# A change to a kernel

A Trainium2 kernel in raw Bass. Each change is traced through the code before it is run; then its result is given, and at the end why.

## The inputs

The reference program's inputs, by name, type and shape:

~~~text
L0_attn_inp: float32 [4, 2048, 512]
L0_attn_W_in: float32 [512, 2048]
L0_attn_conv_w: float32 [4, 1, 1024]
L0_attn_conv_b: float32 [1024]
L0_attn_W_x: float32 [1024, 32]
L0_attn_W_dt: float32 [1024, 1024]
L0_attn_b_dt: float32 [1024]
L0_attn_W_out: float32 [1024, 512]
L0_attn_A: float32 [1024, 16]
L0_attn_D: float32 [1024]
L0_ffn_W_r: float32 [512, 512]
L0_ffn_W_k: float32 [512, 512]
L0_ffn_W_v: float32 [512, 512]
L0_ffn_mu_r: float32 [512]
L0_ffn_mu_k: float32 [512]
~~~

## The kernel

This version passes the check below. Parts that the changes do not touch are left out, as marked.

~~~python
from contextlib import ExitStack
import concourse.bass as bass
from concourse import mybir
F32 = mybir.dt.float32
F32R = mybir.dt.float32r
ALU = mybir.AluOpType
ACT = mybir.ActivationFunctionType
P = 128
BATCH, SEQ, DM = 4, 2048, 512
DI, DS, KC = 1024, 16, 4
EPS = 1e-5
NB = DM // P
ND = DI // P
PAD_L, PAD_R = 1, 2
FT = 512
FJ = FT // P
FC = SEQ // FT
NX = FC
T = 256
TJ = T // P
TH = T + PAD_L + PAD_R
MC = SEQ // T
SG = 4
SD = 2
NG = DS // SG
NU = NG * ND
NC = 4
NX2 = 2
NH = 8
NM = 4
NL = 4
NA = 3
NP = 2
ROW = SEQ + PAD_L + PAD_R
def ffn_phase(nc, name, x_in, w_r, w_k, w_v, mu_r, mu_k, out, ahead, hT_pad=None):
# ... lines 36 to 38 left out
    with ExitStack() as ctx:
        def sb(n, shape, dt=F32):
            return ctx.enter_context(nc.sbuf_tensor(f"{name}_{n}", shape, dt))
        def sem(n):
            return ctx.enter_context(nc.semaphore(f"{name}_{n}"))
# ... lines 44 to 47 left out
        half = sb("half", [P, FJ])
# ... lines 49 to 76 left out
        ps_kr = [ctx.enter_context(nc.psum_tensor(f"{name}_ps_kr{n}", [P, 512], F32)) for n in range(2)]
        ps_v = [ctx.enter_context(nc.psum_tensor(f"{name}_ps_v{n}", [P, 512], F32)) for n in range(FJ)]
        ps_t = [ctx.enter_context(nc.psum_tensor(f"{name}_ps_t{n}", [P, 512], F32)) for n in range(2)]
# ... lines 80 to 126 left out
        W_ORDER = (1, 0, 2)
        def groups(nth, of=range(NB)):
            return [(NB * nth + o, W_ORDER[nth], o) for o in of]
        def over_chunks(eng, prologue, body):
            if prologue:
                prologue()
            for b in range(BATCH - 1):
                for c in range(FC):
                    body(b, c, FC * b + c, 0)
            for c in range(FC):
                body(BATCH - 1, c, FC * (BATCH - 1) + c, FC - c)
        def norms_before_2(i, left):
            return 2 * i + 3 - {1: 2, 2: 1}.get(left, 0)
        @block.sync
        def _(sp):
# ... lines 142 to 162 left out
            def body(b, c, i, left):
# ... lines 164 to 172 left out
                if not mixer and left == 1:
# ... lines 174 to 176 left out
                    return
                sp.wait_ge(*((s_xs, i + 1) if mixer else (s_x1, FJ * (i + 1))))
                sp.dma_start(out_v[i], x[c][:, :, :]).then_inc(s_out, 16)
                if left == 0:
# ... lines 181 to 191 left out
        def _(pool):
            nc.gpsimd.memset(ident[:, :], 0.0).then_inc(s_id, 1)
            nc.gpsimd.memset(half[:, :], -0.5).then_inc(s_id, 1)
            pool.wait_ge(s_id, 2)
            nc.gpsimd.affine_select(out=ident[:, :], in_=ident[:, :], compare_op=ALU.not_equal, fill=1.0,
# ... lines 197 to 200 left out
            def power(which, k):
                pool.wait_ge(s_ve, k + 1)
                nc.gpsimd.tensor_tensor(rstd[:, which], ve[:, which], half[:, :], ALU.pow).then_inc(s_rs, 1)
            def shift(i, slot):
                pool.wait_ge(s_tc, NB * (i + 1))
                pool.wait_ge(s_prev, i + 1)
                pool.wait_ge(s_xr, i)
                nc.gpsimd.tensor_tensor(dsh[:, :, :], xhT[:, slot, :, 1:FT + 1], xhT[:, slot, :, 0:FT],
                                        ALU.subtract).then_inc(s_dsh, 1)
            def first_shift():
                pool.wait_ge(s_prev, 1)
                for f in range(NB):
                    pool.wait_ge(s_tc, f + 1)
                    nc.gpsimd.tensor_tensor(dsh[:, f, :], xhT[:, 0, f, 1:FT + 1], xhT[:, 0, f, 0:FT],
                                            ALU.subtract).then_inc(s_dsh0, 1)
            def prologue():
                power(0, 0)
                first_shift()
                power(0, 1)
                shift(1, 1)
                power(0, 2)
            def body(b, c, i, left):
                if left == 0 or left > 2:
                    shift(i + 2, c % 2)
                if mixer:
                    power(1, norms_before_2(i, left))
                if left == 0 or left > 3:
                    power(0, norms_before_2(i, left) + 1 if mixer else i + 3)
            over_chunks(pool, prologue, body)
        @block.scalar
        def _(act):
            def copy_weights(nth, of=range(NB)):
                for g, n, o in groups(nth, of):
                    act.wait_ge(s_wt, g + 1)
                    nc.scalar.activation(w_hi[:, n, o, :], ps_t[o % 2][:, :], ACT.Copy).then_inc(s_wh, 1)
            def first_high_xk():
                for f in range(NB):
                    act.wait_ge(s_mk, f + 1)
                    nc.scalar.activation(xk_hi[:, f, :], mix[:, f, :], ACT.Copy).then_inc(s_hi0, 1)
            def copy_xhT(i, slot, seq_start):
                if not (isinstance(i, int) and i < 2):
                    act.wait_ge(s_xr, i - 1)
                if seq_start:
                    nc.scalar.activation(xhT[:, slot, :, 0], ident[:, 0:NB], ACT.Copy, scale=0.0).then_inc(s_prev, 1)
                else:
                    act.wait_ge(s_tc, NB * i)
                    nc.scalar.activation(xhT[:, slot, :, 0], xhT[:, 1 - slot, :, FT], ACT.Copy).then_inc(s_prev, 1)
                for f in range(NB):
                    act.wait_ge(s_t, NB * i + f + 1)
                    nc.scalar.activation(xhT[:, slot, f, 1:FT + 1], ps_t[f % 2][:, :], ACT.Copy).then_inc(s_tc, 1)
            def high_xk(i):
                if not (isinstance(i, int) and i == 0):
                    act.wait_ge(s_kr, 2 * NB * i - NB)
                act.wait_ge(s_mk, NB * (i + 1))
                nc.scalar.activation(xk_hi[:, :, :], mix[:, :, :], ACT.Copy).then_inc(s_hi, 1)
            def high_xr(i):
                if not (isinstance(i, int) and i == 0):
                    act.wait_ge(s_kr, 2 * NB * i)
                act.wait_ge(s_mr, NB * (i + 1))
                nc.scalar.activation(xr_hi[:, :, :], mix[:, :, :], ACT.Copy).then_inc(s_hi, 1)
            def copy_k(i, tiles=range(NB)):
                for d in tiles:
                    act.wait_ge(s_kr, 2 * NB * i + d + 1)
                    nc.scalar.activation(ka[:, d, :], ps_kr[d % 2][:, :], ACT.Relu).then_inc(s_kre, 1)
                    act.wait_ge(s_kre, 2 * NB * i + d + 1)
                    nc.scalar.activation(ka[:, d, :], ka[:, d, :], ACT.Square).then_inc(s_sq, 1)
                    act.wait_ge(s_sq, NB * i + d + 1)
                    nc.scalar.activation(ka_hi[:, d, :], ka[:, d, :], ACT.Copy).then_inc(s_relu, 1)
            def copy_r(i, tiles):
                if not (isinstance(i, int) and i == 0):
                    act.wait_ge(s_x1, FJ * i)
                for j in tiles:
                    act.wait_ge(s_kr, 2 * NB * i + NB + j + 1)
                    nc.scalar.activation(rt[:, j, :], ps_kr[j % 2][:, :], ACT.Tanh, scale=0.5).then_inc(s_kre, 1)
            def second_norm(i, c):
                act.wait_ge(s_nb, i + 1)
                for j in range(FJ):
                    nc.scalar.activation(h2[:, j, :], x[c][:, j, :], ACT.Identity, bias=shift2[:, j:j + 1],
                                         scale=rstd[:, 1, j:j + 1]).then_inc(s_h2, 1)
            def add_second_norm(i, c):
                for j in range(FJ):
                    ins = nc.scalar.activation(x[c][:, j, :], x[c][:, j, :], ACT.Identity, bias=shift2[:, j:j + 1],
                                               scale=gain2[:, j:j + 1])
                ins.then_inc(s_xs, 1)
            def copy_h2T(i, blocks):
                for f in blocks:
                    act.wait_ge(s_t2, NB * i + f + 1)
                    nc.scalar.activation(h2T[:, f, 0:FT], ps_t[f % 2][:, :], ACT.Copy).then_inc(s_t2c, 1)
            def prologue():
                act.wait_ge(s_id, 3)
                copy_weights(0)
                copy_xhT(0, 0, True)
                first_high_xk()
                copy_weights(1, range(2))
                copy_k(0, range(2))
                high_xr(0)
                copy_weights(1, range(2, NB))
                copy_k(0, range(2, NB))
                copy_weights(2)
                copy_xhT(1, 1, False)
                copy_r(0, range(2))
                high_xk(1)
                copy_r(0, range(2, FJ))
                high_xr(1)
# ... lines 305 to 328 left out
        def _(dve):
            V = nc.vector
            def moments(src, j):
                V.bn_stats(out=stats[:, j, :], in_=src[:, j, :]).then_inc(s_st, 1)
            def statistics(which, k):
                st = 2 * FJ * k
                dve.wait_ge(s_st, st + FJ)
                V.memset(mark[:, :], 0.0)
                for j in range(FJ):
                    V.bn_aggr(out=mv[:, which, j, :], in_=stats[:, j, :]).then_inc(s_st, 1)
                dve.wait_ge(s_st, st + 2 * FJ)
                V.tensor_scalar(ve[:, which], mv[:, which, :, 1], EPS, None, ALU.add).then_inc(s_ve, 1)
                dve.wait_ge(s_rs, k + 1)
            def norm(which, src, dst, k, done, before):
                for j in range(FJ):
                    moments(src, j)
                statistics(which, k)
                before()
                for j in range(FJ):
                    V.tensor_scalar(dst[:, j, :], src[:, j, :], mv[:, which, j, 0:1], rstd[:, which, j:j + 1],
                                    ALU.subtract, ALU.mult).then_inc(done, 1)
            def norm1(i, slot, k, nth):
                dve.wait_ge(s_x[slot], 16 * nth)
                def free():
                    if not (isinstance(i, int) and i == 0):
                        dve.wait_ge(s_t, NB * i)
                norm(0, x[slot], hx, k, s_hx, free)
# ... lines 356 to 369 left out
            def mixed_k(i, slot):
                mixed(i, slot, 1, xk_lo, xk_hi, s_mk, s_xk)
            def mixed_r(i, slot):
                mixed(i, slot, 0, xr_lo, xr_hi, s_mr, s_xr)
            def split_k(i):
                for d in range(NB):
                    dve.wait_ge(s_relu, NB * i + d + 1)
                    V.tensor_tensor(ka_lo[:, d, :], ka[:, d, :], ka_hi[:, d, :].bitcast(F32),
                                    ALU.subtract).then_inc(s_ka, 1)
            def centre(half):
                for c in range(2 * half, 2 * half + 2):
                    dve.wait_ge(s_mean, c + 1)
                    for f in range(NB):
                        w = ahead.w_in[:, f, 512 * c:512 * (c + 1)]
                        ins = V.tensor_tensor(w, w, ps_kr[c % 2][:, :], ALU.subtract)
                    ins.then_inc(s_cen, 1)
            def split_weights(nth, of=range(NB)):
                for g, n, o in groups(nth, of):
                    dve.wait_ge(s_wh, g + 1)
                    V.tensor_tensor(w_lo[:, n, o, :], ps_t[o % 2][:, :], w_hi[:, n, o, :].bitcast(F32),
                                    ALU.subtract).then_inc(s_wc, 1)
            def first_mixed_k():
                dve.wait_ge(s_mu, 2 * 16)
                for f in range(NB):
                    dve.wait_ge(s_dsh0, f + 1)
                    V.scalar_tensor_tensor(out=mix[:, f, :], in0=dsh[:, f, :], scalar=mu[:, 1, f:f + 1],
                                           in1=xhT[:, 0, f, 0:FT], op0=ALU.mult, op1=ALU.add).then_inc(s_mk, 1)
                for f in range(NB):
                    dve.wait_ge(s_hi0, f + 1)
                    ins = V.tensor_tensor(xk_lo[:, f, :], mix[:, f, :], xk_hi[:, f, :].bitcast(F32), ALU.subtract)
                ins.then_inc(s_xk, 1)
# ... lines 401 to 451 left out
        def _(pe):
            M = nc.tensor
            def turn_weights(nth, of=range(NB)):
                for g, n, c in groups(nth, of):
                    if c == 0:
                        pe.wait_ge(s_w[n], 16)
                    if c >= 2 or nth == 2:
                        pe.wait_ge(s_wc, g - 1)
                    elif nth == 1:
                        pe.wait_ge(s_tc, NB - 1 + c)
                    for o in range(NB):
                        ins = M.transpose(ps_t[c % 2][:, o * P:(o + 1) * P],
                                          w_nat[n][:, o, c * P:(c + 1) * P], ident[:, :])
                    ins.then_inc(s_wt, 1)
            def turn(i, src, ready, done, copied_before, blocks=range(NB)):
                pe.wait_ge(ready, FJ * (i + 1))
                for f in blocks:
                    copied_before(f)
                    for j in range(FJ):
                        ins = M.transpose(ps_t[f % 2][:, j * P:(j + 1) * P], src[:, j, f * P:(f + 1) * P], ident[:, :])
                    ins.then_inc(done, 1)
            def turn1(i):
                def bank(f):
                    if f >= 2:
                        pe.wait_ge(s_tc, NB * i + f - 1)
                    elif isinstance(i, int) and i < 2:
                        pe.wait_ge(s_wc, (2 * i + 1) * NB - 1 + f)
                    elif mixer and not (isinstance(i, int) and i < 3):
                        pe.wait_ge(s_t2c, NB * (i - 2))
                    else:
                        pe.wait_ge(s_tc, NB * i)
                turn(i, hx, s_hx, s_t, bank)
            def turn2(i, blocks=range(NB)):
                def bank(f):
                    if f >= 2:
                        pe.wait_ge(s_t2c, NB * i + f - 1)
                    elif isinstance(i, int) and i >= BATCH * FC - 2:
                        pe.wait_ge(s_tc, NB * BATCH * FC)
                        if i == BATCH * FC - 1:
                            pe.wait_ge(s_t2c, NB * i)
                    else:
                        pe.wait_ge(s_tc, NB * (i + 3))
                turn(i, h2, s_h2, s_t2, bank, blocks)
            def bank_free(n, first):
                if not (first and n < 2):
                    pe.wait_ge(s_kre, n - 1)
            def split_product(ps, terms):
                last = len(terms) - 1
                for n, (a_hi, a_lo, b_hi, b_lo) in enumerate(terms):
                    M.matmul(ps, a_hi, b_lo, start=(n == 0), stop=False)
                    M.matmul(ps, a_hi, b_hi, start=False, stop=False)
                    ins = M.matmul(ps, a_lo, b_hi, start=False, stop=(n == last))
                return ins
            def k_products(i, tiles=range(NB)):
                pe.wait_ge(s_xk, i + 1)
                for d in tiles:
                    bank_free(2 * NB * i + d, isinstance(i, int) and i == 0 and d < 2)
                    o = slice(d * P, (d + 1) * P)
                    ins = split_product(ps_kr[d % 2][:, :], [
                        (w_hi[:, 1, f, o], w_lo[:, 1, f, o], xk_hi[:, f, :], xk_lo[:, f, :]) for f in range(NB)])
                    ins.then_inc(s_kr, 1)
            def r_products(i, tiles=range(FJ)):
                pe.wait_ge(s_xr, i + 1)
                for j in tiles:
                    bank_free(2 * NB * i + NB + j, False)
                    t = slice(j * P, (j + 1) * P)
                    ins = split_product(ps_kr[j % 2][:, :], [
                        (xr_hi[:, f, t], xr_lo[:, f, t], w_hi[:, 0, f, :], w_lo[:, 0, f, :]) for f in range(NB)])
                    ins.then_inc(s_kr, 1)
            def v_products(i, c):
                pe.wait_ge(s_ka, NB * (i + 1))
                if c == 0:
                    pe.wait_ge(s_xk, i + 2)
                else:
                    pe.wait_ge(s_vt, FJ * i)
                for j in range(FJ):
                    t = slice(j * P, (j + 1) * P)
                    ins = split_product(ps_v[j][:, :], [
                        (ka_hi[:, d, t], ka_lo[:, d, t], w_hi[:, 2, d, :], w_lo[:, 2, d, :]) for d in range(NB)])
                    ins.then_inc(s_v, 1)
            def prologue():
                pe.wait_ge(s_id, 3)
                turn_weights(0)
                turn1(0)
                turn_weights(1, range(2))
                k_products(0, range(2))
                turn_weights(1, range(2, NB))
                k_products(0, range(2, NB))
                turn_weights(2)
                turn1(1)
                r_products(0)
            def w_in_means(half):
                for c in range(2 * half, 2 * half + 2):
                    if half:
                        pe.wait_ge(s_cen, c - 1)
                    for f in range(NB):
                        ins = M.matmul(ps_kr[c % 2][:, :], mean_w[:, :], ahead.w_in[:, f, 512 * c:512 * (c + 1)],
                                       start=(f == 0), stop=(f == NB - 1))
                    ins.then_inc(s_mean, 1)
            def body(b, c, i, left):
# ... lines 552 to 557 left out
                if mixer and left == 1:
                    w_in_means(1)
                if left == 0 or left > 2:
                    turn1(i + 2)
                if left == 0 or left > 1:
                    k_products(i + 1)
                    r_products(i + 1, range(2))
                if mixer:
                    turn2(i, range(2))
                if left == 0 or left > 1:
                    r_products(i + 1, range(2, FJ))
                if mixer:
                    turn2(i, range(2, NB))
            over_chunks(pe, prologue, body)
def bcast(ap, n):
    return ap.unsqueeze(1).to_broadcast([ap.shape[0], n, ap.shape[1]])
def mixer_phase(nc, hT_pad, xs_in, ahead, w_dt, w_out, w_k, mu_r, mu_k, bc_dram, out):
    xs_v = xs_in.rearrange("b (c j p) d -> (b c) p j d", c=MC, p=P)
    out_v = out.rearrange("b (c j p) d -> (b c) p j d", c=MC, p=P)
    LAST = BATCH * MC - 1
    with ExitStack() as ctx:
        def sb(n, shape):
            return ctx.enter_context(nc.sbuf_tensor(f"mx_{n}", shape, F32))
        def sem(n):
            return ctx.enter_context(nc.semaphore(f"mx_{n}"))
# ... lines 583 to 585 left out
        w_out_sb = sb("w_out", [P, ND, DM])
        cw, cb, bdt, d_sb, a_sb = ahead.cw, ahead.cb, ahead.bdt, ahead.d, ahead.a
        hst = sb("hst", [P, ND, DS])
        hT = [ahead.hT0, sb("hT1", [P, NB, TH])]
        u = sb("u", [P, 2, ND, T])
        en = sb("en", [P, 2, T])
        dl = sb("dl", [P, NL, T])
        du = sb("du", [P, 2, T])
        gy = sb("gy", [P, 2, ND, T])
        bs = sb("bs", [P, NG, SG, T])
        cs = sb("cs", [P, NG, SG, T])
        bc = sb("bc", [2 * DS, T])
        dbu = sb("dbu", [P, NM, SG, T])
        hc = sb("hc", [P, NC, SD, T])
        hx = sb("hx", [P, NX2, SD, T])
        hp = sb("hp", [P, NH, SG - SD, T])
        xo = sb("xo", [P, TJ, DM])
        yt = sb("yt", [P, 2, T])
        ps_y = [ctx.enter_context(nc.psum_tensor(f"mx_ps_y{n}", [P, 512], F32)) for n in range(2)]
        ps_c = ctx.enter_context(nc.psum_tensor("mx_ps_c", [P, 512], F32))
        ps_da = [ctx.enter_context(nc.psum_tensor(f"mx_ps_da{n}", [P, SD, T], F32)) for n in range(NA)]
        ps_m = [ctx.enter_context(nc.psum_tensor(f"mx_ps_m{n}", [P, 512], F32)) for n in range(NP)]
# ... lines 608 to 631 left out
        s_m1 = sem("dbu_ready")
        s_da = sem("da_ready")
        s_sc = sem("scanned")
        s_kd = sem("psum_state_kept")
# ... lines 636 to 655 left out
        IN_AT = [NG * b - NU - 9 for b in range(ND)]
        GATE_AT = [NG * b - 11 for b in range(ND)]
        BC_AT, CLEAR = [-10], -1
        DU_AT = [NG * b - 2 for b in range(ND)]
        SB = ND // 2
        DT_AT = [NG * b - 8 for b in range(ND)]
        U_SILU_AT = [SB * NG * k - NU + 5 for k in range(ND // SB)]
        Z_SILU_AT = [SB * NG * k + 5 for k in range(ND // SB)]
        YT_AT = [NG * b + NG + 5 for b in range(ND)]
        BACK_AT = [NG * b + NG + 5 for b in range(ND)]
        YG_AT = [NG * b + NG + 6 for b in range(ND)]
        OUT_AT = [NU - 6, NU - 2, NU + 2, NU + 10, NU + 13, NU + 14, NU + 15, NU + 18]
        OUT_PARTS = len(OUT_AT) // TJ
        LAST_OUT_AT = [24, 26]
        RES_AT = [NU - 7, NU + 12]
        EVAC_AT = [NU + 12, NU + 20]
        TAPS, ZCOPY, COPY = 1, 1, 2
        RELU, EXP, LOG, ADD = 2, 2, 3, 5
        KEEP_LAG, SUMC_LAG, SUM_LAG = 1, 3, 4
        TIMES = list(range(0, NU - NG, 2)) + list(range(NU - NG, NU))
        TIMES_AT = [n + 4 if n < NU - NG else n + 3 for n in TIMES]
        EARLIEST = IN_AT[0]
        DA_BANK = [p % NA for p in range(2 * NU - 1)] + [1]
        ALL_IN_PSUM = (4, 5, 20, 21)
        NE = len(ALL_IN_PSUM)
        def in_psum(p):
            return p % 2 == 0 or p % (2 * NU) // 2 in ALL_IN_PSUM
        def extra(n):
            return sum(m < n for m in ALL_IN_PSUM)
        def step_to(n):
            k = 1
            while n - k in ALL_IN_PSUM:
                k += 1
            return k
        def last_in_sbuf(n):
            while n % NU in ALL_IN_PSUM:
                n -= 1
            return n
        def is0(i):
            return isinstance(i, int) and i == 0
        def due(units, n, i, lag=0):
            shifts = [s for s in (2, 1, 0, -1) if not isinstance(i, int) or 0 <= i + s <= LAST]
            return [(b, s) for s in shifts for b, at in enumerate(units) if at + lag == n - NU * s]
        def due_before(units, n, lag=0):
            return [(b, c) for c in (1, 0) for b, at in enumerate(units) if at + lag + NU * c == n]
        def due_after(units, n, lag=0):
            return [b for b, at in enumerate(units) if at + lag == NU + n]
        def y_sum(b):
            return ps_y[b % 2][:, 0:T]
        def m_bank(b):
            return ps_m[b % 2]
        def in_bank(b):
            return ps_m[(b + 1) % 2]
        def over_chunks(eng, prologue, body, epilogue=None):
            if prologue:
                prologue()
            for c in range(MC):
                body(c, c % 2, c == 0)
            with eng.Fori(1, BATCH - 1) as b:
                for c in range(MC):
                    body(MC * b + c, c % 2, c == 0)
            for c in range(MC):
                body(MC * (BATCH - 1) + c, c % 2, c == 0)
            if epilogue:
                epilogue()
        @block.sync
        def _(sp):
            def load_hT(b, c, par):
                sp.dma_start(hT[par][:, :, :], hT_pad[:, :, bass.ds(ROW * b + T * c, TH)]).then_inc(s_ht[par], 16)
            def spread(g, dst, done, first):
                rows = bc_dram[first + SG * g:first + SG * (g + 1), :].rearrange("s t -> (s t)")
                sp.dma_start(dst[:, g].rearrange("p s t -> p (s t)"),
                             rows.unsqueeze(0).to_broadcast([P, SG * T])).then_inc(done[g], 16)
            def store_bc(i):
                sp.wait_ge(s_bc, 16 * (i + 1))
                sp.dma_start(bc_dram[:, :], bc[:, :]).then_inc(s_bcd, 16)
            def store_out(i):
                sp.wait_ge(s_o, TJ * (i + 1))
                sp.dma_start(out_v[i], xo[:, :, :]).then_inc(s_out, 16)
            def chunk(i, par, b_next, c_next):
# ... lines 736 to 747 left out
                for g in range(NG):
                    sp.wait_ge(s_m2, NU * i + NU - NG + g + 1)
                    sp.wait_ge(s_pr, NU * i + NU - NG + g + 1)
                    spread(g, cs, s_cl, DS)
            load_hT(0, 1, 1)
            sp.dma_start(w_dt_sb[:, :, :], w_dt.rearrange("(f p) n -> p f n", p=P)).then_inc(s_wdt, 16)
# ... lines 754 to 759 left out
            for g in range(NG):
                spread(g, bs, s_bl, 0)
                spread(g, cs, s_cl, DS)
                if g < 2:
                    sp.wait_ge(s_bl[g], 16)
            def last_pair(b):
                for par in range(2):
                    chunk(MC * b + MC - 2 + par, par, b + 1, par)
# ... lines 768 to 791 left out
        def _(pool):
            G = nc.gpsimd
# ... lines 794 to 797 left out
            def add_log(c, b):
                d = dl[:, b % NL, :]
                pool.wait_ge(s_sp, ND * c + (b + 1))
                G.tensor_tensor(d, d, en[:, b % 2, :], ALU.add).then_inc(s_dl, 1)
            def times_b(i, n, k):
                b, g = divmod(n, NG)
                if b == 0:
                    for m in range(k):
                        pool.wait_ge(s_bl[g + m], 16 * (i + 1))
                if g == 0:
                    pool.wait_ge(s_du, ND * i + b + 1)
                if not (is0(i) and n < NM):
                    pool.wait_ge(s_sc, 2 * NU * i + 2 * (n - NM + 2))
                G.tensor_tensor(dbu[:, n % NM:n % NM + k].rearrange("p n s t -> p (n s) t"),
                                bs[:, g:g + k].rearrange("p n s t -> p (n s) t"),
                                bcast(du[:, b % 2, :], k * SG), ALU.mult).then_inc(s_m1, k)
            def times_c(c, n):
                if not in_psum(2 * n + 1):
                    times_c_sbuf(c, n)
            def times_c_sbuf(c, n):
                b, g = divmod(n, NG)
                k = 1 if b == ND - 1 else 2
                if b == 0:
                    for m in range(k):
                        pool.wait_ge(s_cl[g + m], 16 * (c + 1))
                h = hp[:, n % NH:n % NH + k, :, :]
                pool.wait_ge(s_st, NU * c + (n + k))
                G.tensor_tensor(h, h, cs[:, g:g + k, SD:SG, :], ALU.mult).then_inc(s_pr, k - 1 + step_to(n))
            def delta_u(c, cp, b):
                pool.wait_ge(s_dl, ND * c + b + 1)
                G.tensor_tensor(du[:, b % 2, :], dl[:, b % NL, :], u[:, cp, b, :], ALU.mult).then_inc(s_du, 1)
            def prologue():
                for n in range(EARLIEST, 0):
                    for b, c in due_before(DT_AT, n, ADD):
                        add_log(c, b)
                    for b, c in due_before(DU_AT, n):
                        delta_u(c, c, b)
            def body(i, par, first):
                for n in range(NU):
                    if is0(i) and n < 2:
                        times_b(i, n, 1)
                    elif n % 2 == 0:
                        times_b(i, n, 2)
                    for bb, s in due(DU_AT, n, i):
                        delta_u(i + s, (par + s) % 2, bb)
                    for m, s in due(TIMES_AT, n, i):
                        times_c(i + s, TIMES[m])
                    for bb, s in due(DT_AT, n, i, ADD):
                        add_log(i + s, bb)
            def epilogue():
                for n in range(NU):
                    for m in due_after(TIMES_AT, n):
                        times_c(LAST, TIMES[m])
            over_chunks(pool, prologue, body, epilogue)
        @block.scalar
        def _(act):
            A = nc.scalar
            def first_tap(c, cp, b):
                act.wait_ge(s_pi, ND * c + (b + 1))
                if not (isinstance(c, int) and c < 2):
                    act.wait_ge(s_du, ND * (c - 2) + (b + 1))
                A.activation(u[:, cp, b, :], in_bank(b)[:, 0:T], ACT.Identity, bias=cb[:, b:b + 1],
                             scale=cw[:, 0, b:b + 1]).then_inc(s_c0, 1)
            def silu_u(c, cp, k):
                q = u[:, cp, SB * k:SB * (k + 1), :]
                act.wait_ge(s_cq, ND * c + SB * (k + 1))
                A.activation(q, q, ACT.Silu).then_inc(s_u, SB)
            def copy_y(c, b):
                act.wait_ge(s_r, NU * c + NG * (b + 1))
                A.activation(yt[:, b % 2, :], y_sum(b), ACT.Copy).then_inc(s_yt, 1)
            def skip(c, cp, b):
                act.wait_ge(s_u, ND * (c + 1))
                act.wait_ge(s_yt, ND * c + (b + 1))
                A.activation(y_sum(b), u[:, cp, b, :], ACT.Copy, scale=d_sb[:, b:b + 1]).then_inc(s_yd, 1)
            def copy_z(c, cp, b):
                act.wait_ge(s_pz, ND * c + (b + 1))
                if b == 0 and not (isinstance(c, int) and c < 2):
                    act.wait_ge(s_po, TJ * (c - 1))
                A.activation(gy[:, cp, b, :], m_bank(b)[:, 0:T], ACT.Copy).then_inc(s_zc, 1)
            def silu_z(c, cp, k):
                q = gy[:, cp, SB * k:SB * (k + 1), :]
                act.wait_ge(s_zc, ND * c + SB * (k + 1))
                A.activation(q, q, ACT.Silu).then_inc(s_zs, SB)
            def residual(c, j):
                act.wait_ge(s_x, 16 * (c + 1))
                if j == 0:
                    act.wait_ge(s_bc, 16 * (c + 2))
                else:
                    act.wait_ge(s_o, TJ * c + j)
                A.activation(ps_c[:, :], xo[:, j, :], ACT.Copy).then_inc(s_ri, 1)
            def copy_out(c, j):
                act.wait_ge(s_po, TJ * c + (j + 1))
                A.activation(xo[:, j, :], ps_c[:, :], ACT.Copy).then_inc(s_o, 1)
            def clear_bc(c):
                if not (isinstance(c, int) and c < 2):
                    act.wait_ge(s_o, TJ * (c - 1))
                A.activation(ps_c[0:2 * DS, 0:T], w_x_sb[0:2 * DS, :, :].rearrange("p k n -> p (k n)"), ACT.Copy,
                             scale=0.0).then_inc(s_bz, 1)
            def copy_bc(c):
                act.wait_ge(s_pb, c + 1)
                if not is0(c):
                    act.wait_ge(s_bcd, 16 * c)
                A.activation(bc[:, :], ps_c[0:2 * DS, 0:T], ACT.Copy).then_inc(s_bc, 16)
            def relu(c, b):
                act.wait_ge(s_pd, ND * c + (b + 1))
                if not (is0(c) and b < 2):
                    act.wait_ge(s_dl, ND * c + (b - 1))
                A.activation(en[:, b % 2, :], m_bank(b)[:, 0:T], ACT.Abs, bias=bdt[:, b:b + 1]).then_inc(s_abs, 1)
                A.activation(dl[:, b % NL, :], m_bank(b)[:, 0:T], ACT.Relu, bias=bdt[:, b:b + 1]).then_inc(s_rl, 1)
            def exp_neg(c, b):
                act.wait_ge(s_abs, ND * c + (b + 1))
                A.activation(en[:, b % 2, :], en[:, b % 2, :], ACT.Exp, scale=-1.0).then_inc(s_en, 1)
            def log(c, b):
                act.wait_ge(s_en, ND * c + (b + 1))
                A.activation(en[:, b % 2, :], en[:, b % 2, :], ACT.Ln, bias=1.0).then_inc(s_sp, 1)
            def keep(c, n):
                if in_psum(2 * n + 1):
                    return
                b, g = divmod(n, NG)
                act.wait_ge(s_sc, 2 * (NU * c + n + 1))
                A.activation(hst[:, b, SG * g + SD:SG * (g + 1)], hp[:, n % NH, :, T - 1], ACT.Copy).then_inc(s_st, step_to(n))
            def before(p):
                return max(q for q in range(p - 2 * NU, p) if DA_BANK[q % (2 * NU)] == DA_BANK[p])
            def bank_scanned(i, p):
                if not is0(i) or before(p) >= 0:
                    act.wait_ge(s_sc, 2 * NU * i + (before(p) + 1))
            def keep_psum(i, p):
                m = before(p)
                if is0(i) and m < 0:
                    return
                n = m // 2
                b, g = divmod(n % NU, NG)
                if m % 2 == 0:
                    act.wait_ge(s_m2, NU * i + (n + 1))
                    A.activation(hst[:, b, SG * g:SG * g + SD], ps_da[DA_BANK[p]][:, :, T - 1], ACT.Copy).then_inc(s_kd, 1)
                    act.wait_ge(s_kd, NU * i + (n + 1))
                else:
                    act.wait_ge(s_m2x, NE * i + extra(n) + 1)
                    A.activation(hst[:, b, SG * g + SD:SG * (g + 1)], ps_da[DA_BANK[p]][:, :, T - 1], ACT.Copy).then_inc(s_kdx, 1)
                    act.wait_ge(s_kdx, NE * i + extra(n) + 1)
            def prologue():
                act.wait_ge(s_wv, 16 * 6)
                A.preload_act_table_set("silu_and_others")
                for n in range(EARLIEST, 0):
                    for b, c in due_before(BC_AT, n + 1, COPY):
                        copy_bc(c)
                    for b, c in due_before(IN_AT, n, TAPS):
                        if not (b == 0 and c == 1):
                            first_tap(c, c, b)
                    if n == DT_AT[0] + RELU:
                        A.preload_act_table_set("natural_log_exp_and_others")
                    for b, c in due_before(DT_AT, n, RELU):
                        relu(c, b)
                        if b == 0:
                            exp_neg(c, b)
                            log(c, b)
                            first_tap(1, 1, 0)
                    for b, c in due_before(GATE_AT, n, ZCOPY):
                        copy_z(c, c, b)
                    for b, c in due_before(BC_AT, n, CLEAR):
                        clear_bc(c)
                    for b, c in due_before(DT_AT, n, EXP):
                        if b > 0:
                            exp_neg(c, b)
                    for b, c in due_before(DT_AT, n, LOG):
                        if b > 0:
                            log(c, b)
                    if due_before(Z_SILU_AT, n):
                        A.preload_act_table_set("silu_and_others")
                    for k, c in due_before(U_SILU_AT, n):
                        silu_u(c, c, k)
                    for k, c in due_before(Z_SILU_AT, n):
                        silu_z(c, c, k)
                    if due_before(Z_SILU_AT, n):
                        A.preload_act_table_set("natural_log_exp_and_others")
            def body(i, par, first):
                for n in range(NU):
                    b, g = divmod(n, NG)
                    if g == 0:
                        act.wait_ge(s_dl, ND * i + b + 1)
                    for half in range(2):
                        p = 2 * n + half
                        if in_psum(before(p)):
                            keep_psum(i, p)
                        else:
                            bank_scanned(i, p)
                        for k in range(SD):
                            s = SG * g + SD * half + k
                            ins = A.activation(ps_da[DA_BANK[p]][:, k, :], dl[:, b % NL, :], ACT.Exp, scale=a_sb[:, b, s:s + 1])
                        ins.then_inc(s_da, 1)
                        if half == 0:
                            for bb, s in due(DT_AT, n, i, RELU):
                                relu(i + s, bb)
                            for bb, s in due(IN_AT, n, i, TAPS):
                                first_tap(i + s, (par + s) % 2, bb)
                            for bb, s in due(YT_AT, n, i):
                                copy_y(i + s, bb)
                                skip(i + s, (par + s) % 2, bb)
                    if n >= KEEP_LAG:
                        keep(i, n - KEEP_LAG)
                    elif not is0(i):
                        keep(i - 1, NU + n - KEEP_LAG)
                    for bb, s in due(GATE_AT, n, i, ZCOPY):
                        copy_z(i + s, (par + s) % 2, bb)
                    for bb, s in due(BC_AT, n, i, CLEAR):
                        clear_bc(i + s)
                    for bb, s in due(BC_AT, n, i, COPY):
                        copy_bc(i + s)
                    for j, s in due(EVAC_AT, n, i):
                        copy_out(i + s, j)
                    for j, s in due(RES_AT, n, i):
                        if not (isinstance(i, int) and i + s == LAST):
                            residual(i + s, j)
                    for bb, s in due(DT_AT, n, i, EXP):
                        exp_neg(i + s, bb)
                    for bb, s in due(DT_AT, n, i, LOG):
                        log(i + s, bb)
                    if due(Z_SILU_AT, n, i):
                        A.preload_act_table_set("silu_and_others")
                        for k, s in due(Z_SILU_AT, n, i):
                            silu_z(i + s, (par + s) % 2, k)
                        for k, s in due(U_SILU_AT, n, i):
                            silu_u(i + s, (par + s) % 2, k)
                        A.preload_act_table_set("natural_log_exp_and_others")
            def epilogue():
                for n in range(NU):
                    if n < KEEP_LAG:
                        keep(LAST, NU + n - KEEP_LAG)
                    for b in due_after(YT_AT, n):
                        copy_y(LAST, b)
                        skip(LAST, LAST % 2, b)
            over_chunks(act, prologue, body, epilogue)
        @block.vector
        def _(dve):
            V = nc.vector
            def weights():
                dve.wait_ge(s_wv, 16 * 6)
            def conv(c, cp, b, step):
                q = u[:, cp, b, :]
                if step == 1:
                    dve.wait_ge(s_c0, ND * c + (b + 1))
                else:
                    dve.wait_ge(s_cv, (KC - 2) * ND * c + ((KC - 2) * b + step - 1))
                V.scalar_tensor_tensor(out=q, in0=in_bank(b)[:, step:step + T], scalar=cw[:, step, b:b + 1],
                                       in1=q, op0=ALU.mult, op1=ALU.add).then_inc(s_cq if step == KC - 1 else s_cv, 1)
            def gated(c, cp, b):
                q = gy[:, cp, b, :]
                dve.wait_ge(s_zs, ND * c + (b + 1))
                dve.wait_ge(s_yb, ND * c + (b + 1))
                V.tensor_tensor(q, y_sum(b), q, ALU.mult).then_inc(s_g, 1)
            def last_residual(j):
                dve.wait_ge(s_po, TJ * LAST + (j + 1))
                dve.wait_ge(s_x, 16 * (LAST + 1))
                V.tensor_tensor(xo[:, j, :], ps_m[j][:, :], xo[:, j, :], ALU.add).then_inc(s_o, 1)
            def scan(i, n, half, k, first):
                b, g = divmod(n, NG)
                p = 2 * n + half
                if k == 0:
                    dve.wait_ge(s_da, 2 * NU * i + (p + 1))
                s = SD * half + k
                da = ps_da[DA_BANK[p]][:, k, :]
                ins = V.tensor_tensor_scan(da if in_psum(p) else hp[:, n % NH, k, :], da, dbu[:, n % NM, s, :],
                                           0.0 if first else hst[:, b, SG * g + s:SG * g + s + 1], ALU.mult, ALU.add)
                if k == SD - 1:
                    ins.then_inc(s_sc, 1)
            def times_c(i, n):
                b, g = divmod(n, NG)
                dve.wait_ge(s_sc, 2 * NU * i + (2 * n + 1))
                if b == 0:
                    dve.wait_ge(s_cl[g], 16 * (i + 1))
                if not (is0(i) and n < NC):
                    dve.wait_ge(s_rc, NU * i + (n - NC + 1))
                V.tensor_tensor(hc[:, n % NC, :, :], ps_da[DA_BANK[2 * n]][:, :, :], cs[:, g, 0:SD, :],
                                ALU.mult).then_inc(s_m2, 1)
            def times_c_second(i, n):
                g, e = n % NG, extra(n)
                dve.wait_ge(s_sc, 2 * NU * i + (2 * n + 2))
                if not (is0(i) and e < NX2):
                    dve.wait_ge(s_rcx, NE * i + (e - NX2 + 1))
                V.tensor_tensor(hx[:, e % NX2, :, :], ps_da[DA_BANK[2 * n + 1]][:, :, :], cs[:, g, SD:SG, :],
                                ALU.mult).then_inc(s_m2x, 1)
            def prologue():
                weights()
                for n in range(EARLIEST, 0):
                    for b, c in due_before(IN_AT, n, TAPS):
                        for step in range(1, KC):
                            conv(c, c, b, step)
            def finish(i, par, n):
                for b, s in due(YG_AT, n, i):
                    gated(i + s, (par + s) % 2, b)
            def taps(i, par, n, step):
                for b, s in due(IN_AT, n, i, TAPS):
                    conv(i + s, (par + s) % 2, b, step)
            def body(i, par, first):
                for n in range(NU):
                    if not first:
                        dve.wait_ge(s_st, NU * i + last_in_sbuf(n - NU) + 1)
                        if n == 0:
                            dve.wait_ge(s_kd, NU * i - 2)
                        if n == NU - 2:
                            dve.wait_ge(s_kd, NU * i)
                        if n in ALL_IN_PSUM[:1]:
                            dve.wait_ge(s_kdx, NE * i)
                    dve.wait_ge(s_m1, NU * i + (n + 1))
                    if not (is0(i) and n < NH):
                        dve.wait_ge(s_r, NU * i + last_in_sbuf(n - NH) + 1)
                    scan(i, n, 0, 0, first)
                    if n - 1 in ALL_IN_PSUM:
                        times_c_second(i, n - 1)
                    scan(i, n, 0, 1, first)
                    scan(i, n, 1, 0, first)
                    taps(i, par, n, 1)
                    times_c(i, n)
                    taps(i, par, n, 2)
                    scan(i, n, 1, 1, first)
                    finish(i, par, n)
                    taps(i, par, n, 3)
            def epilogue():
                for n in range(NU):
                    for b in due_after(YG_AT, n):
                        gated(LAST, LAST % 2, b)
                for j in range(TJ):
                    last_residual(j)
            over_chunks(dve, prologue, body, epilogue)
        @block.tensor
        def _(pe):
            M = nc.tensor
            def input_product(c, cp, b):
                if is0(c):
                    if b >= 2:
                        pe.wait_ge(s_cq, b - 1)
                elif not (isinstance(c, int) and c == 1 and b == 0):
                    pe.wait_ge(s_rl, ND * (c - 1) + b)
                if b == 0:
                    pe.wait_ge(s_ht[cp], 8 * (c - cp) + 16)
                for f in range(NB):
                    ins = M.matmul(in_bank(b)[:, 0:TH], w_in_sb[:, f, b * P:(b + 1) * P], hT[cp][:, f, :],
                                   start=(f == 0), stop=(f == NB - 1))
                ins.then_inc(s_pi, 1)
            def gate_product(c, cp, b):
                if isinstance(c, int) and c == LAST and b > 0:
                    pe.wait_ge(s_rl, ND * c + b - 1)
                else:
                    pe.wait_ge(s_cq, ND * (c + 1) + b)
                for f in range(NB):
                    ins = M.matmul(m_bank(b)[:, 0:T], w_in_sb[:, f, DI + b * P:DI + (b + 1) * P], hT[cp][:, f, PAD_L:PAD_L + T],
                                   start=(f == 0), stop=(f == NB - 1))
                ins.then_inc(s_pz, 1)
            def bc_product(c, cp):
                pe.wait_ge(s_bz, c + 1)
                pe.wait_ge(s_u, ND * (c + 1))
                for k in range(ND):
                    ins = M.matmul(ps_c[0:2 * DS, 0:T], w_x_sb[:, k, :], u[:, cp, k, :],
                                   start=False, stop=(k == ND - 1), skip_group_check=True)
                ins.then_inc(s_pb, 1)
            def dt_product(c, cp, b):
                pe.wait_ge(s_zc, ND * c + (b + 1))
                pe.wait_ge(s_u, ND * (c + 1))
                for k in range(ND):
                    ins = M.matmul(m_bank(b)[:, 0:T], w_dt_sb[:, k, b * P:(b + 1) * P], u[:, cp, k, :],
                                   start=(k == 0), stop=(k == ND - 1))
                ins.then_inc(s_pd, 1)
            def out_product(c, cp, j, bs):
                if bs[0] == 0:
                    pe.wait_ge(s_ri, TJ * c + (j + 1))
                pe.wait_ge(s_g, ND * c + (bs[-1] + 1))
                for b in bs:
                    ins = M.matmul(ps_c[:, :], gy[:, cp, b, j * P:(j + 1) * P], w_out_sb[:, b, :],
                                   start=False, stop=(b == ND - 1), skip_group_check=True)
                if bs[-1] == ND - 1:
                    ins.then_inc(s_po, 1)
            def last_out_product(j, bs):
                if bs[0] == 0:
                    pe.wait_ge(s_rl, ND * (LAST + 1))
                pe.wait_ge(s_g, ND * LAST + (bs[-1] + 1))
                for b in bs:
                    ins = M.matmul(ps_m[j][:, :], gy[:, LAST % 2, b, j * P:(j + 1) * P], w_out_sb[:, b, :],
                                   start=(b == 0), stop=(b == ND - 1), skip_group_check=True)
                if bs[-1] == ND - 1:
                    ins.then_inc(s_po, 1)
            def turn_onto(b, pair, first):
                for k in range(SD):
                    for j in range(TJ):
                        ins = M.matmul(y_sum(b)[:, j * P:(j + 1) * P], pair[:, k, j * P:(j + 1) * P], ident[:, :],
                                       is_transpose=True, start=(first and k == 0 and j == 0), stop=False,
                                       skip_group_check=True)
                return ins
            def sum_psum_states(c, n):
                b, g = divmod(n, NG)
                if g == 0 and not (is0(c) and b < 2):
                    pe.wait_ge(s_g, ND * c + (b - 1))
                pe.wait_ge(s_m2, NU * c + (n + 1))
                turn_onto(b, hc[:, n % NC], g == 0).then_inc(s_rc, 1)
            def sum_states(c, n):
                b = n // NG
                if n in ALL_IN_PSUM:
                    e = extra(n)
                    pe.wait_ge(s_m2x, NE * c + e + 1)
                    turn_onto(b, hx[:, e % NX2], False).then_inc(s_rcx, 1)
                else:
                    pe.wait_ge(s_pr, NU * c + (n + 1))
                    turn_onto(b, hp[:, n % NH], False).then_inc(s_r, step_to(n))
            def turn_back(c, b):
                pe.wait_ge(s_yd, ND * c + (b + 1))
                for j in range(TJ):
                    ins = M.matmul(y_sum(b)[:, j * P:(j + 1) * P], yt[:, b % 2, j * P:(j + 1) * P], ident[:, :],
                                   is_transpose=True, start=False, stop=(j == TJ - 1), skip_group_check=True)
                ins.then_inc(s_yb, 1)
            def prologue():
                for n in range(EARLIEST, 0):
                    for b, c in due_before(DT_AT, n):
                        pe.wait_ge(s_wdt, 16)
                        dt_product(c, c, b)
                    for b, c in due_before(GATE_AT, n):
                        gate_product(c, c, b)
                    for b, c in due_before(IN_AT, n):
                        if not (b == 0 and c == 1):
                            input_product(c, c, b)
                    if n == DT_AT[0]:
                        input_product(1, 1, 0)
                    for b, c in due_before(BC_AT, n):
                        pe.wait_ge(s_wv, 16 * 6)
                        bc_product(c, c)
                pe.wait_ge(s_id, 2)
                pe.wait_ge(s_wo, 16)
            def body(i, par, first):
                for n in range(NU):
# ... lines 1225 to 1228 left out
                    for part, s in due(OUT_AT, n, i):
                        if isinstance(i, int) and i + s == LAST:
                            continue
                        j, k = divmod(part, OUT_PARTS)
                        out_product(i + s, (par + s) % 2, j, range(ND // OUT_PARTS * k, ND // OUT_PARTS * (k + 1)))
                    for b, s in due(BC_AT, n, i):
# ... lines 1235 to 1268 left out
class Ahead:
    def __init__(self, nc, ctx, w_in, conv_w, conv_b, w_x, b_dt, d_vec, a_mat):
        def sb(n, shape):
            return ctx.enter_context(nc.sbuf_tensor(f"mx_{n}", shape, F32))
        def sem(n):
            return ctx.enter_context(nc.semaphore(f"mx_{n}"))
# ... lines 1275 to 1300 left out
    def tokens(self, n):
        return self.w_in[:, n, :].rearrange("p (j d) -> p j d", j=FJ)
    def channels(self, n):
        return self.w_in[:, n, :].rearrange("p (f t) -> p f t", f=NB)
def program(nc, inp, w_in, conv_w, conv_b, w_x, w_dt, b_dt, w_out, a_mat, d_vec, w_r, w_k, w_v, mu_r, mu_k, out):
    xs = nc.dram_tensor("xs_scratch", (BATCH, SEQ, DM), F32).ap()
    x2 = nc.dram_tensor("x2_scratch", (BATCH, SEQ, DM), F32).ap()
    hT_pad = nc.dram_tensor("hT_scratch", (P, NB, BATCH * ROW), F32).ap()
    bc_dram = nc.dram_tensor("bc_scratch", (2 * DS, T), F32).ap()
    with ExitStack() as ctx:
        ahead = Ahead(nc, ctx, w_in, conv_w, conv_b, w_x, b_dt, d_vec, a_mat)
        ffn_phase(nc, "f1", inp, w_r, w_k, w_v, mu_r, mu_k, xs, ahead, hT_pad)
        mixer_phase(nc, hT_pad, xs, ahead, w_dt, w_out, w_k, mu_r, mu_k, bc_dram, x2)
        ffn_phase(nc, "f2", x2, w_r, w_k, w_v, mu_r, mu_k, out, ahead)
_INS = ["L0_attn_inp", "L0_attn_W_in", "L0_attn_conv_w", "L0_attn_conv_b", "L0_attn_W_x", "L0_attn_W_dt",
        "L0_attn_b_dt", "L0_attn_W_out", "L0_attn_A", "L0_attn_D", "L0_ffn_W_r", "L0_ffn_W_k", "L0_ffn_W_v",
        "L0_ffn_mu_r", "L0_ffn_mu_k"]
def kernel(**inputs):
# ... lines 1319 to 1323 left out
    for name in _INS:
        a = np.ascontiguousarray(inputs[name])
        arrays[f"in_{name}"] = a
        args.append(nc.dram_tensor(f"in_{name}", a.shape, mybir.dt.from_np(a.dtype), kind="ExternalInput").ap())
    args.append(nc.dram_tensor("out_dram", (BATCH, SEQ, DM), F32, kind="ExternalOutput").ap())
# ... lines 1329 to 1332 left out
~~~

## The check

Each version is built for the chip and then run in the instruction-level simulator with its race detector on. The run must end, and the outputs must be finite and agree with the reference within bounds. A version can fail by a data race, a semaphore race, a deadlock, NaN or inf, wrong values, a read of memory that it has not written, or a refusal by the build. The simulator fills memory that was never written with NaN and refuses most reads of bytes that still belong to an earlier tile.

## Change 1, to the kernel above

~~~diff
--- before.py
+++ after.py
@@ -676,8 +676,10 @@
         TIMES_AT = [n + 4 if n < NU - NG else n + 3 for n in TIMES]
         EARLIEST = IN_AT[0]
         DA_BANK = [p % NA for p in range(2 * NU - 1)] + [1]
-        ALL_IN_PSUM = (4, 5, 20, 21)
+        ALL_IN_PSUM = (10, 11, 26, 27)
         NE = len(ALL_IN_PSUM)
+        def before_visit(n):
+            return any(n % NU == (at + 1) % NU for at in Z_SILU_AT)
         def in_psum(p):
             return p % 2 == 0 or p % (2 * NU) // 2 in ALL_IN_PSUM
         def extra(n):
@@ -935,6 +937,17 @@
                     act.wait_ge(s_m2x, NE * i + extra(n) + 1)
                     A.activation(hst[:, b, SG * g + SD:SG * (g + 1)], ps_da[DA_BANK[p]][:, :, T - 1], ACT.Copy).then_inc(s_kdx, 1)
                     act.wait_ge(s_kdx, NE * i + extra(n) + 1)
+            def decay(i, p):
+                if in_psum(before(p)):
+                    keep_psum(i, p)
+                else:
+                    bank_scanned(i, p)
+                n, half = divmod(p, 2)
+                b, g = divmod(n, NG)
+                for k in range(SD):
+                    s = SG * g + SD * half + k
+                    A.activation(ps_da[DA_BANK[p]][:, k, :], dl[:, b % NL, :], ACT.Exp,
+                                 scale=a_sb[:, b, s:s + 1]).then_inc(s_da, 1)
             def prologue():
                 act.wait_ge(s_wv, 16 * 6)
                 A.preload_act_table_set("silu_and_others")
@@ -976,16 +989,10 @@
                     if g == 0:
                         act.wait_ge(s_dl, ND * i + b + 1)
                     for half in range(2):
-                        p = 2 * n + half
-                        if in_psum(before(p)):
-                            keep_psum(i, p)
-                        else:
-                            bank_scanned(i, p)
-                        for k in range(SD):
-                            s = SG * g + SD * half + k
-                            ins = A.activation(ps_da[DA_BANK[p]][:, k, :], dl[:, b % NL, :], ACT.Exp, scale=a_sb[:, b, s:s + 1])
-                        ins.then_inc(s_da, 1)
-                        if half == 0:
+                        if before_visit(n) and half == 0:
+                            continue
+                        decay(i, 2 * n + half)
+                        if half == 0 or before_visit(n):
                             for bb, s in due(DT_AT, n, i, RELU):
                                 relu(i + s, bb)
                             for bb, s in due(IN_AT, n, i, TAPS):
@@ -997,6 +1004,8 @@
                         keep(i, n - KEEP_LAG)
                     elif not is0(i):
                         keep(i - 1, NU + n - KEEP_LAG)
+                    if before_visit(n + 1):
+                        decay(i, 2 * n + 2)
                     for bb, s in due(GATE_AT, n, i, ZCOPY):
                         copy_z(i + s, (par + s) % 2, bb)
                     for bb, s in due(BC_AT, n, i, CLEAR):
@@ -1052,8 +1061,7 @@
             def scan(i, n, half, k, first):
                 b, g = divmod(n, NG)
                 p = 2 * n + half
-                if k == 0:
-                    dve.wait_ge(s_da, 2 * NU * i + (p + 1))
+                dve.wait_ge(s_da, DS * ND * i + (SD * p + k + 1))
                 s = SD * half + k
                 da = ps_da[DA_BANK[p]][:, k, :]
                 ins = V.tensor_tensor_scan(da if in_psum(p) else hp[:, n % NH, k, :], da, dbu[:, n % NM, s, :],
@@ -1105,9 +1113,12 @@
                     if n - 1 in ALL_IN_PSUM:
                         times_c_second(i, n - 1)
                     scan(i, n, 0, 1, first)
+                    if before_visit(n):
+                        times_c(i, n)
                     scan(i, n, 1, 0, first)
                     taps(i, par, n, 1)
-                    times_c(i, n)
+                    if not before_visit(n):
+                        times_c(i, n)
                     taps(i, par, n, 2)
                     scan(i, n, 1, 1, first)
                     finish(i, par, n)
~~~

### Trace

1. The hunks, in order.
- Constants: `ALL_IN_PSUM` becomes (10, 11, 26, 27) and `before_visit` is new. This touches `in_psum`, `extra`, `step_to`, `last_in_sbuf`, and through them `hp`, `hx`, `hst`, `s_st`, `s_r`, `s_pr`, `s_m2x`, `s_kdx`, `s_rcx`.
- ACT `decay(i, p)`: the old inline block, with `s_da` now incremented per k (banks `ps_da[0..2]`).
- ACT body: at `before_visit(n)` half 0 is skipped; relu, first_tap, copy_y and skip follow half 1.
- ACT body: `decay(i, 2 * n + 2)` is issued after `keep` when `before_visit(n + 1)`.
- DVE `scan`: waits on `s_da` for every k.
- DVE body: `times_c` moves before `scan(i, n, 1, 0)` at `before_visit(n)`.

2. Numbers. ND = 8, NG = 4, NU = 32, SB = 4, so `Z_SILU_AT` = [5, 21] and `before_visit` holds for n = 6 and 22. The early decays are p = 12 (unit 5) and p = 44 (unit 21). `DA_BANK[p]` = p % 3 for p ≤ 62, and `DA_BANK[63]` = 1. Hence before(12) = 9, before(13) = 10, before(44) = 41, before(45) = 42.

3. `s_da` count. The decay order on ACT stays p = 0, 1, …, 11, 12, 13, …; each p is issued once, with 2 increments, 128 per chunk, which equals `DS * ND`. Scan p = 0, k = 0 waits for 1; p = 12, k = 1 for 26; p = 63, k = 1 for 128. Only ACT increments, so each value names one activation.

4. Does the per-k wait leave two engines in one PSUM tile? `ps_da` is `[P, SD, T]` fp32: 2 × 256 × 4 = 2048 bytes, one bank, all four quadrants. Before the change `ins.then_inc(s_da, 1)` sat on the k = 1 activation, so both writes were complete before the first scan. Now `scan(i, n, half, 0)` waits for `SD * p + 1`, which the k = 0 activation supplies. The k = 1 activation follows with no wait and writes `ps_da[bank][:, 1, :]`, while DVE reads `[:, 0, :]` and, for even p, writes it back (`da if in_psum(p)`).

5. Does another wait order the k = 1 write before that scan? Trip i = 0, n = 0: `first` skips the `s_st` waits, `is0(i) and n < NH` skips `s_r`, leaving `s_m1 ≥ 1` and `s_da ≥ 1`. `s_m1` comes from `times_b(0, 0, 1)` on Pool, which waits on `s_bl[0]` and `s_du ≥ 1`. Pool's prologue waits on `s_dl` and `s_sp`, and `s_sp` comes from `log` calls of ACT's prologue, all earlier than `decay(0, 0)`. The taps in DVE's prologue wait on `s_c0` from ACT's prologue as well. No chain passes through the k = 1 activation. The reverse order is absent too: that activation waits on nothing from DVE. For p = 1, `scan(0, 0, 1, 0)` waits for 3 while increment 4 writes the other half of bank 1. The Trainium skill, page "PSUM — Partial Sum Buffer", states that ScalarE and VectorE touching one bank and quadrant together collide even at disjoint columns, and that guards go by bank, not address. This is an unordered pair on bank `ps_da[0]` from the first scan on, repeated for every p.

6. Early `decay(i, 12)`: is `dl` ready? n = 6 gives b = 1; unit 5 has b = 1 too, and `act.wait_ge(s_dl, ND * i + b + 1)` ran at n = 4. For p = 44, b = 5 and the wait ran at n = 20. before(12) = 9, with n = 4 no longer in `ALL_IN_PSUM`, so `bank_scanned` waits `s_sc ≥ 64i + 10`; `keep(i, 4)` just before waits `2 * (32i + 5)`, the same value. p = 41 belongs to n = 20, likewise in SBUF. Bank 0 and bank 2 are free at those points.

7. `decay(i, 13)` at n = 6: before = 10, even, so `keep_psum` waits `s_m2 ≥ 32i + 6`, from `times_c(i, 5)` in DVE unit 5, which needs p = 10 scanned and `s_rc ≥ 32i + 2`. No cycle arises. The `s_kd` sequence keeps its order, since `keep_psum` calls follow p.

8. Moved `times_c(i, 6)`: it waits `s_sc ≥ 64i + 13`, incremented by `scan(i, 6, 0, 1)` directly before it, so the same-engine read of bank 0 is guarded. It waits `s_rc ≥ 32i + 3` for `hc[:, 2]`. Does that sum depend on unit 6's half 1? `sum_psum_states(c, 2)` needs `s_m2 ≥ 32c + 3` only; its place in the PE body is left out. ACT meanwhile writes bank 1 (p = 13), a different bank.

9. Relu, first_tap, copy_y at n = 6 now come after `decay(13)` and still once per unit. `relu` at n = 6 is b = 3 (`DT_AT[3] + RELU` = 6), writing `dl[:, 3]`; the decays read `dl[:, 1]`. `exp_neg` of b = 3 comes later in the unit and waits on `s_abs`.

10. New `ALL_IN_PSUM`. `step_to(12)` = 3, so `keep(i, 12)` lifts `s_st` from 10 to 13, total 32 per chunk. `TIMES` holds even n below 28 with k = 2: n = 10 and 26 are skipped as whole pairs. n = 8 waits `s_st ≥ 10` and leaves `s_pr` at 10; n = 12 adds 1 + 3, giving 14; n = 28 (k = 1) adds 3 to 26, giving 29. SP's wait `s_pr ≥ 29` for g = 0 is met there. It protects `cs[:, g]`; `times_c_second(i, 26)` and `(i, 27)` read g = 2, 3 and precede `times_c(i, 30)`, `(i, 31)` on DVE, which the `s_m2` waits name. `s_kdx` comes from p = 24, 26, 56, 58 with extra + 1 = 1…4, and DVE waits `4i` at n = 10 before reading those `hst` columns. DVE's `s_r` waits use `last_in_sbuf`: n = 18 waits 10, n = 20 waits 13, both values reached. `hx` slot e = 2 waits `s_rcx ≥ 4i + 1`, long issued.

11. `keep_psum` at p = 24 waits `s_m2x ≥ 4i + 1` from `times_c_second(i, 10)`, issued in unit 11 after `scan(i, 11, 0, 0)`, which needs p = 22 only. DVE reaches it without p = 24.

12. Weighing. Counts, `hst` hand-over and ordering for progress close in steps 3 and 6 to 11. Step 5 stands: the scan of half k = 0 and the ACT write of half k = 1 share one bank with nothing ordering them, first at i = 0, p = 0. The missing order holds on every schedule; actual overlap depends on DVE already waiting at `s_da`. The bytes are disjoint, so the report rests on bank-level checking, and the Trainium skill does not say at which granularity the race detector works. The forecast is a PSUM bank conflict on `ps_da`.

Verdict before the run: it fails with a data race (chance of passing: 22 in 100).

### Result

The version failed with a data race.

~~~text
PsumBankConflict: PSUM bank conflict (core 0): DVE READ(mx_ps_da0) and the earlier Activation WRITE(mx_ps_da0) both use PSUM bank 3, partitions 0-31, and nothing orders them: the earlier instruction is Activation instruction #598 and engine DVE is only synchronized with Activation instructions through #597.
Prior Instruction I-10351 : ACT Activation out=[dt.float32@mx_ps_da0_set+256:[[512, 128], [1, 256]]] in=[dt.float32@mx_dl_set:[[1024, 128], [1, 256]], 0, dt.float32@mx_a_set+1:[[128, 128], [1, 1]], 0] func=ActivationFunctionType.Exp  update:S[mx_da_ready]++1
Current Instruction I-24148 : DVE TensorScalarPtr wait:S[mx_da_ready]>=1 out=[dt.float32@mx_ps_da0_set:[[512, 128], [1, 256]]] in=[dt.float32@mx_ps_da0_set:[[512, 128], [1, 256]], 0, dt.float32@mx_dbu_set:[[4096, 128], [1, 256]]] op0=AluOpType.mult reverse0=False op1=AluOpType.add reverse1=False apply_transpose=False is_tensor_scalar_addr=False is_scalar_tensor_tensor=True is_tensor_tensor_scan=True negate_second_output=False 
~~~

## Trying a fix

Step 5 found it: DVE's wait `S[mx_da_ready]>=1` counts the k = 0 `Exp` only, while #598, writing `mx_ps_da0_set+256`, is k = 1 in the same bank. The scan must await both increments, `SD * (p + 1)`, at every p.

~~~diff
--- before.py
+++ after.py
@@ -1062,5 +1062,5 @@
                 b, g = divmod(n, NG)
                 p = 2 * n + half
-                dve.wait_ge(s_da, DS * ND * i + (SD * p + k + 1))
+                dve.wait_ge(s_da, DS * ND * i + SD * (p + 1))
                 s = SD * half + k
                 da = ps_da[DA_BANK[p]][:, k, :]
~~~

ACT increments `s_da` twice per p, so the first scan now waits for 2 and p = 63 for 128 per chunk: both writes of a bank precede its scans. Neither write depends on its own scan, so no cycle arises. Early decays, moved `times_c` and the new `ALL_IN_PSUM` stay. A new risk is `copy_y` of b = 2, whose `s_r` count 12 is met only by unit 12's sum, likely placed before `turn_back`. Chance of passing: 88 in 100.

The patched version passed the check.

The run confirms the one-line patch under the check; it was not run on a chip. It cures the fault, since DVE touches a bank only after both of its writes. Given up is the overlap of the k = 0 scan with the k = 1 `Exp`: the per-k increments remain, but no printed wait uses the odd counts. The forecast's placement of unit 12's sum before `turn_back` guessed at left-out lines. No other printed place needs the mend.

## Why change 1 failed

The rule that decides the case is the bank rule of the Trainium skill, page "PSUM — Partial Sum Buffer": two engines that access one bank and quadrant at the same time collide even at disjoint columns. Before the change, one increment on the last activation of each half and the k = 0 wait for `p + 1` put both writes first. By that page, a chip raises `PSUM_COLLISION` when the two accesses overlap in time, and can then read wrong data or drop a write; that was not run.

The trace in hindsight. Steps 4 and 5 decided it. One detail of step 9 is off: `IN_AT` plus `TAPS` gives 4b - 40 and `YT_AT` gives 4b + 9, so no first_tap or copy_y is due at n = 6 or 22, and of the calls moved behind half 1 only relu runs there. This does not touch the verdict. The result settles the doubt of step 12: the detector reports by bank and partitions, although the bytes are disjoint. Step 8 and the "long issued" `s_rcx` remark in step 10 rested on the left-out PE body. Step 12 counted progress as closed, but step 10 took up only DVE's `s_r` waits: ACT's `copy_y` waits for 12 (b = 2) and 28 (b = 6) within a chunk, which only the sums of units 12 and 28 reach, and the place of those sums in the PE body is left out too. The patched version keeps the lines traced in steps 6 to 11, and the check found no second fault in it.

To carry over. When a change splits one completion increment into one per slice of a PSUM tile, compute whether the slices share a 2 KiB bank and quadrant. If they do, a reader on another engine has to be ordered with every write into that bank and quadrant, not only with the write of its own slice: it waits for the last of them, or a later write waits for the reader.
